# A change to a kernel

A Trainium2 kernel in raw Bass. Each change is traced through the code before it is run; then its result is given, and at the end why.

## The inputs

From the reference program:

~~~python
kernel_name = 'mk_audio_tower_d1_tok_audfeat512_r4_428c8b'
~~~

The reference program's inputs, by name, type and shape:

~~~text
x: float32 [16, 512, 128]
L0_tok_W0: float32 [128, 1024]
L0_tok_b0: float32 [128]
L0_tok_pos0: float32 [1, 127, 128]
L0_tok_W1: float32 [128, 2048]
L0_tok_b1: float32 [128]
L0_tok_pos1: float32 [1, 63, 128]
L0_tok_W2: float32 [128, 4096]
L0_tok_b2: float32 [128]
L0_tok_pos2: float32 [1, 31, 128]
L0_tok_scale_emb: float32 [3, 128]
L0_attn_w_qkv: float32 [384, 128]
L0_attn_w_agg: float32 [128, 128]
L0_attn_b_agg: float32 [128]
L0_ffn_expert_weights: float32 [1024, 2]
L0_ffn_expert_indices: int32 [1024, 2]
L0_ffn_w1: float32 [8, 128, 512]
L0_ffn_w2: float32 [8, 512, 128]
~~~

## The kernel

This version passes the check below. Parts that the changes do not touch are left out, as marked.

~~~python
from contextlib import ExitStack
import concourse.bass as bass
from concourse import mybir
F32 = mybir.dt.float32
F32R = mybir.dt.float32r
I32 = mybir.dt.int32
U32 = mybir.dt.uint32
ALU = mybir.AluOpType
ACT = mybir.ActivationFunctionType
AX_X = mybir.AxisListType.X
P = 128
BATCH, CTX = 16, 512
PATCHES = (8, 16, 32)
N_SCALE = tuple((CTX - p) // (p // 2) + 1 for p in PATCHES)
N_AT = (0, N_SCALE[0], N_SCALE[0] + N_SCALE[1])
N = sum(N_SCALE)
N0, N1 = P, N - P
TILE_N = (N0, N1)
NE = N + 1
TAPS = sum(PATCHES)
TAP_AT = (0, PATCHES[0], PATCHES[0] + PATCHES[1])
GROUP = 8
GROUPS = BATCH // GROUP
# ... lines 24 to 29 stand in the diff
FFN_B = -(-T_FFN // N)
FJ = 2 * FFN_B
COLS = FJ * TOP_K
def ffn_rows(b, t):
    return max(0, min(TILE_N[t], T_FFN - N * b - P * t))
# ... lines 35 to 42 stand in the diff
assert TILES_BEFORE[-1] == N_TILES
WT_PARTS = ((0, 4), (4, 8), (8, 16), (16, 24), (24, 32), (32, 40), (40, 48), (48, 56))
X_SUBS = (1, 1)
X_PARTS = tuple((g, 0, 128 * m, 128 * m + 128) for g in range(GROUPS) for m in range(4))
UNITS = tuple(u for g in range(GROUPS) for u in (
# ... lines 48 to 62 stand in the diff
def steps_of(u):
    scale, g, pieces = UNITS[u]
    return [(u, k, i, c) for i in range(len(pieces)) for k in range(3) for c in range(PATCHES[scale])]
LEFT = [s for u in range(FIRST, len(UNITS)) for s in steps_of(u)]
def unit_ends():
# ... lines 68 to 74 stand in the diff
                    ends[(c, half)] = s[0]
            at += much
    assert at == len(LEFT), (at, len(LEFT))
# ... lines 78 to 82 left out
def w_parts_for(scale):
    return 1 + max(n for n, (lo, hi) in enumerate(WT_PARTS) if lo < TAP_AT[scale] + PATCHES[scale])
def x_parts_for(scale, g, piece):
    first, n, b0, nb = piece
    end = (first + n - 1) * (PATCHES[scale] // 2) + PATCHES[scale]
# ... lines 88 to 94 stand in the diff
        def sem(name):
            return ctx.enter_context(nc.semaphore(name))
        x_of = (x0, x1)
        bias_sb = sb("bias_sb", [P, 6])
        comb = sb("comb", [P, N])
        wqkv_sb = sb("wqkv_sb", [P, 5, P])
        wagg_sb = sb("wagg_sb", [P, P])
        bagg_sb = sb("bagg_sb", [P, P])
        c_sb = sb("c_sb", [P, C_END])
# ... lines 104 to 126 left out
        o_sb = sb("o_sb", [P, 2, P])
        o_T = sb("o_T", [P, N])
# ... lines 129 to 139 stand in the diff
        lt_t = sb("lt_t", [P, EXPERTS, EXPERTS])
        base_e = sb("base_e", [P, EXPERTS])
        end_e = sb("end_e", [P, EXPERTS])
        base_s = sb("base_s", [P, EXPERTS])
        slot_f = sb("slot_f", [P, COLS])
        slot_u = sb("slot_u", [P, COLS], U32)
        te_t = sb("te_t", [P, N_TILES, EXPERTS])
        te_f = sb("te_f", [P, N_TILES])
        te_i = sb("te_i", [P, N_TILES], I32)
        zero = sb("zero", [P, P])
        stats2 = sb("stats2", [P, 2, 6])
# ... lines 151 to 159 stand in the diff
                nc.sbuf_tensor("x_hi1", x_shape(1), F32R) as x_hi1, \
                nc.sbuf_tensor("w_raw", [P, TAPS, P], F32) as w_raw, \
                nc.sbuf_tensor("w_hi", [P, TAPS, P], F32R) as w_hi:
            pass
        with nc.sbuf_tensor("x_lo0", x_shape(0), F32R) as x_lo0, \
                nc.sbuf_tensor("x_gap0", x_shape(0), F32), \
                nc.sbuf_tensor("x_lo1", x_shape(1), F32R) as x_lo1, \
# ... lines 167 to 169 left out
        x_raw, x_hi, x_lo = (x_raw0, x_raw1), (x_hi0, x_hi1), (x_lo0, x_lo1)
        w1_sb = sb("w1_sb", [P, EXPERTS, FFN])
# ... lines 172 to 190 stand in the diff
        zero_set, z_cleared = sem("zero_set"), sem("z_cleared")
        pads_set, psum_set = sem("pads_set"), sem("psum_set")
        consts_r = sem("consts_r")
        comb_ready = sem("comb_ready")
        w_hi_ready, w_lo_ready = sem("w_hi_ready"), sem("w_lo_ready")
        x_hi_ready, x_lo_ready = sem("x_hi_ready"), sem("x_lo_ready")
        tok_done, hT_ready = sem("tok_done"), sem("hT_ready")
        h_turned, h_ready = sem("h_turned"), sem("h_ready")
        stats_ready, mv_ready = sem("stats_ready"), sem("mv_ready")
        eps_added, rstd_ready, hb_ready = sem("eps_added"), sem("rstd_ready"), sem("hb_ready")
        z_ready, z_turned, zT_ready = sem("z_ready"), sem("z_turned"), sem("zT_ready")
        q_done, k_done, v_done = sem("q_done"), sem("k_done"), sem("v_done")
        q_hi_ready, q_ready = sem("q_hi_ready"), sem("q_ready")
        k_hi_ready, k_ready, v_ready = sem("k_hi_ready"), sem("k_ready"), sem("v_ready")
        s1_done, max_ready = sem("s1_done"), sem("max_ready")
        max_placed, nmaxT_ready = sem("max_placed"), sem("nmaxT_ready")
        s2_done, probs_ready = sem("s2_done"), sem("probs_ready")
        pv_done, o_raw_ready, o_turned = sem("pv_done"), sem("o_raw_ready"), sem("o_turned")
        rden_ready, o_ready, on_turned, oT_ready = (
            sem("rden_ready"), sem("o_ready"), sem("on_turned"), sem("oT_ready"))
# ... lines 211 to 224 stand in the diff
        def _(sp):
            def load_wt(n):
                lo, hi = WT_PARTS[n]
# ... lines 228 to 245 stand in the diff
            load_wt(1)
            load_x(2)
# ... lines 248 to 271 stand in the diff
            def store_h1(b):
# ... lines 273 to 287 stand in the diff
                    for i in range(2):
                        sp.wait_ge(scattered[i], 16 * TOP_K * len([b for b, t in FFN_TILES if b % 2 == i]))
                    sp.wait_ge(tok_done, len(UNITS))
# ... lines 291 to 303 stand in the diff
                    store_h1(c - 1)
            sp.wait_ge(final_out, 32)
            for i in range(2):
                sp.wait_ge(stored[i], 32 * len([b for b in range(FFN_B, BATCH) if b % 2 == i]))
        @block.gpsimd
# ... lines 309 to 320 stand in the diff
            def stage1(b):
                if b == 0:
                    pool.wait_ge(agg_in, 32)
                pool.wait_ge(mv_ready, b * 2 + 2)
                g.tensor_tensor(var_eps[:], mv[:, :, 1], eps_t[:], ALU.add).then_inc(eps_added, 1)
# ... lines 326 to 330 left out
                g.tensor_tensor(hb[:, b % 4], h_sb[:], bagg_sb[:].unsqueeze(1).to_broadcast([P, 2, P]),
                                ALU.add).then_inc(hb_ready, 1)
            def ffn_rstd(b):
                pool.wait_ge(mv2_ready, 2 * b + 2)
                g.tensor_tensor(var_eps2[:], mv2[:, :, 1], eps_t[:], ALU.add).then_inc(eps2_added, 1)
                pool.wait_ge(eps2_added, b + 1)
                g.tensor_tensor(rstd2[:], var_eps2[:], mhalf_t[:], ALU.pow).then_inc(rstd2_ready, 1)
            def scatter(b):
                pool.wait_ge(z2_ready, 2 * b + 2)
# ... lines 340 to 358 stand in the diff
                for i in range(lo, min(hi, ROUND_TILES[n])):
                    e = pool.value_load(te_i[0:1, TILES_BEFORE[n] + i:TILES_BEFORE[n] + i + 1],
                                        min_val=0, max_val=EXPERTS - 1)
                    if n:
                        pool.wait_ge(hid_done, TILES_BEFORE[n - 1] + i + 1)
                    g.tensor_copy(w1_now[:, i, :],
                                  w1_sb[:, bass.ds(e, 1), :].rearrange("p a f -> p (a f)")).then_inc(w1_ready, 1)
            for c in range(-2, BATCH):
                if 0 <= c - 2 < FFN_B:
                    scatter(c - 2)
# ... lines 369 to 385 stand in the diff
            def h_copy(b):
                act.wait_ge(h_turned, b + 1)
# ... lines 388 to 390 left out
                s.copy(h_sb[:], m_ps[:, 1, 0:2 * P].rearrange("p (t d) -> p t d", t=2)).then_inc(h_ready, 1)
            def zT_copy(b):
                act.wait_ge(z_turned, b + 1)
                s.copy(zT[:], m_ps[:, 2, 0:N]).then_inc(zT_ready, 1)
# ... lines 395 to 418 left out
            def gelu(n, i):
                if not (0 <= n < ROUNDS and i < ROUND_TILES[n]):
                    return
                act.wait_ge(hid_done, TILES_BEFORE[n] + i + 1)
# ... lines 423 to 426 left out
            def hi_w(n):
                lo, hi = WT_PARTS[n]
                act.wait_ge(wt_in[n], 16)
                s.copy(w_hi[:, lo:hi], w_raw[:, lo:hi]).then_inc(w_hi_ready, 1)
# ... lines 431 to 437 stand in the diff
            hi_w(1)
            hi_x(2)
            hi_x(3)
            hi_w(2)
            hi_w(3)
            hi_w(4)
# ... lines 444 to 449 stand in the diff
            hi_x(7)
            act.wait_ge(consts_in, 16)
# ... lines 452 to 482 left out
        def _(dve):
            v = nc.vector
            v.memset(m_ps[:], 0.0).then_inc(psum_set, 1)
            def hT_evac(u):
                scale, g, pieces = UNITS[u]
                bank = s_ps[:, u] if u < FIRST else e_ps
                dve.wait_ge(tok_done, u + 1)
                at = 0
                for i, (first, n, b0, nb) in enumerate(pieces):
                    a = UNIT_AT[scale] + first
                    size = GROUP // X_SUBS[g]
                    subs = max(1, nb // size)
                    ps = bank[:, at:at + n * nb].rearrange("p (s n b) -> p s b n", s=subs, n=n)
                    at += n * nb
                    ins = v.tensor_tensor(
                        hT[:, g, b0:b0 + nb, a:a + n].rearrange("p (s b) n -> p s b n", s=subs), ps,
                        comb[:, a:a + n].unsqueeze(1).unsqueeze(1).to_broadcast([P, subs, nb // subs, n]),
                        ALU.add)
                ins.then_inc(hT_ready, 1)
            def lo_w(n):
                lo, hi = WT_PARTS[n]
                dve.wait_ge(w_hi_ready, n + 1)
                v.tensor_tensor(w_lo[:, lo:hi], w_raw[:, lo:hi], w_hi[:, lo:hi].bitcast(F32),
                                ALU.subtract).then_inc(w_lo_ready, 1)
# ... lines 507 to 514 stand in the diff
                ins.then_inc(route, 1)
                dve.wait_ge(route, steps[0])
            def prepare_consts():
# ... lines 518 to 523 stand in the diff
                    v.tensor_scalar(cs, cs, bias_sb[:, i:i + 1], bias_sb[:, 3 + i:4 + i], ALU.add,
                                    ALU.add).then_inc(comb_ready, 1)
                for a in ahead:
# ... lines 527 to 557 stand in the diff
                                ALU.is_le)
                link(v.tensor_tensor(rank[:], rank[:], onehot[:], ALU.mult))
                v.tensor_reduce(te_f[:], te_t[:], AX_X, ALU.add)
                link(v.tensor_reduce(slot_f[:], rank[:], AX_X, ALU.add))
                v.tensor_copy(slot_u[:], slot_f[:])
                v.tensor_scalar(te_i[:], te_f[:], float(EXPERTS - 1), None, ALU.min).then_inc(routed, 1)
# ... lines 564 to 591 left out
            def maxima(b, blk):
                n = TILE_N[blk]
                dve.wait_ge(s1_done, 2 * b + blk + 1)
                for f in range(2):
                    src = s_ps[0:n, 2 * f:2 * f + 2, 0:2 * NE].rearrange("p t (u n) -> p t u n", u=2)[:, :, :, 0:N]
# ... lines 597 to 611 left out
            def residual(b):
# ... lines 613 to 620 left out
                v.tensor_tensor(dst, m_ps[:, 2, 0:2 * P].rearrange("p (t d) -> p t d", t=2),
                                hb[:, b % 4], ALU.add).then_inc(h1_ready, 1)
            def ffn_stats(b):
                dve.wait_ge(h1_ready, b + 1)
                for t in range(2):
                    v.bn_stats(stats2[:, t, :], h1k[:, b, t, :]).then_inc(stats2_ready, 1)
                dve.wait_ge(stats2_ready, 2 * b + 2)
                for t in range(2):
                    v.bn_aggr(mv2[:, t, :], stats2[:, t, :]).then_inc(mv2_ready, 1)
            def ffn_z(b):
                dve.wait_ge(rstd2_ready, b + 1)
# ... lines 632 to 663 stand in the diff
            lo_w(0)
            lo_w(1)
            lo_x(2)
# ... lines 667 to 686 stand in the diff
                if 0 <= c < BATCH:
                    maxima(c, 0)
                if (c - 1, 1) in UNIT_ENDS:
                    hT_evac(UNIT_ENDS[(c - 1, 1)])
# ... lines 691 to 694 left out
                y_evac(n - 1)
                if 0 <= c < BATCH:
# ... lines 697 to 702 stand in the diff
                    zsT_evac(n + 1)
                if 0 <= c + 1 < BATCH:
                    q_low(c + 1)
                if c + 2 < BATCH:
                    ln_stats(c + 2)
                if 0 <= c + 1 < BATCH:
# ... lines 709 to 724 stand in the diff
                scale, g, pieces = UNITS[u]
                first, n, b0, nb = pieces[i]
                st, t = PATCHES[scale] // 2, TAP_AT[scale] + c
                size = GROUP // X_SUBS[g]
# ... lines 729 to 744 stand in the diff
                    mm.then_inc(tok_done, 1)
            def tok_waits(u, k, i):
                scale, g, pieces = UNITS[u]
                if k == 0:
# ... lines 749 to 751 left out
                    pe.wait_ge(x_hi_ready, x_parts_for(scale, g, pieces[i]))
# ... lines 753 to 757 left out
            def tok_some(much):
                for _ in range(much):
                    u, k, i, c = left.pop(0)
                    if c == 0:
                        tok_waits(u, k, i)
                    tok(u, k, i, c)
# ... lines 764 to 779 left out
            def project_q(b):
# ... lines 781 to 783 left out
                for u in range(2):
                    mm = pe.matmul(m_ps[:, 0, u * N:(u + 1) * N], wqkv_sb[:, u, :], zT[:], start=True, stop=True)
                mm.then_inc(q_done, 1)
            def project_k(b):
# ... lines 788 to 791 left out
                for u in range(2):
                    mm = pe.matmul(m_ps[:, 1, u * N:(u + 1) * N], wqkv_sb[:, 2 + u, :], zT[:], start=True, stop=True)
# ... lines 794 to 799 left out
            def four(dst, a, b, blk, u, start, stop):
                n = TILE_N[blk]
                for t in range(HALF):
                    rs = slice(32 * t, 32 * t + 32)
                    mm = pe.matmul(dst[0:n, t, u * NE:(u + 1) * NE], a[rs, u, P * blk:P * blk + n],
                                   b[rs, u, :], start=start, stop=stop)
                return mm
            def s1(b, blk):
                if blk == 0:
                    pe.wait_ge(q_ready, b + 1)
                    pe.wait_ge(k_ready, b + 1)
                    if b:
# ... lines 812 to 818 stand in the diff
                for u in range(2):
                    four(s_ps, q, kh, blk, u, True, False)
                    mm = four(s_ps, q, kl, blk, u, False, True)
                mm.then_inc(s1_done, 1)
            def place_max(b):
# ... lines 824 to 826 left out
                for blk in range(2):
                    n = TILE_N[blk]
                    w = P if blk == 0 else NE - P
                    mm = pe.matmul(m_ps[:, 1, P * blk:P * blk + w], nmax[0:n, blk].rearrange("p t r -> p (t r)"),
                                   ident_r[0:n, 0:w], start=True, stop=True)
                mm.then_inc(max_placed, 1)
            def s2(b, blk):
                q, kh, kl = q_a[:, b % 2], k_hi[:, b % 2], k_lo[:, b % 2]
                if blk == 1:
                    pe.wait_ge(probs_ready, 4 * b + 2)
                n = TILE_N[blk]
                for u in range(2):
                    four(s_ps, kh, q, blk, u, True, False)
                    four(s_ps, kl, q, blk, u, False, False)
                    pe.wait_ge(nmaxT_ready, b + 1)
                    for t in range(HALF):
                        rs = slice(32 * t, 32 * t + 32)
                        mm = pe.matmul(s_ps[0:n, t, u * NE:(u + 1) * NE], sel_r[rs, u, 0:n], nmaxT[rs, :],
                                       start=False, stop=True)
                mm.then_inc(s2_done, 1)
            def pv(b):
                pe.wait_ge(probs_ready, b * 4 + 4)
                pe.wait_ge(v_ready, min(b + 2, BATCH))
                for r in range(2):
                    bank = m_ps[:, 0, r * N:(r + 1) * N]
                    for blk in range(2):
                        n = TILE_N[blk]
                        for t in range(HALF):
                            mm = pe.matmul(bank[32 * t:32 * t + 32, :], v_aug[0:n, b % 2, blk, HALF * r + t, :],
                                           probs[0:n, blk, t, r, 0:N], start=(blk == 0), stop=(blk == 1))
                mm.then_inc(pv_done, 1)
            def o_turn(b):
# ... lines 859 to 863 left out
                for t in range(2):
                    n = TILE_N[t]
                    for r in range(2):
                        mm = pe.transpose(m_ps[0:n, 2, 256 * t + P * r:256 * t + P * (r + 1)],
# ... lines 868 to 878 left out
            def zs_turn(n):
                if not 0 <= n < ROUNDS:
                    return
                pe.wait_ge(zs_in, 16 * (n + 1))
                if n:
                    pe.wait_ge(hidT_ready, TILES_BEFORE[n])
                else:
# ... lines 886 to 892 stand in the diff
                    return
                pe.wait_ge(zsT_ready, n + 1)
                pe.wait_ge(w1_ready, TILES_BEFORE[n] + i + 1)
                if i == 0:
                    pe.wait_ge(k_ready, min(E0 + n + 1, BATCH))
                elif i == 1:
                    if n:
                        pe.wait_ge(y_ready, n)
                else:
                    pe.wait_ge(hidT_ready, TILES_BEFORE[n] + i - 1)
                for c in range(FC):
                    mm = pe.matmul((e_ps if i % 2 else m_ps[:, 1])[:, c * P:(c + 1) * P],
                                   w1_now[:, i, c * P:(c + 1) * P], zsT[:, i, :], start=True, stop=True)
                mm.then_inc(hid_done, 1)
            def down(n, lo, hi):
                if not 0 <= n < ROUNDS:
                    return
                for i in range(lo, min(hi, ROUND_TILES[n])):
                    e = pe.value_load(te_i[0:1, TILES_BEFORE[n] + i:TILES_BEFORE[n] + i + 1],
                                      min_val=0, max_val=EXPERTS - 1)
                    if i == 0:
                        pe.wait_ge(hidT_ready, TILES_BEFORE[n + 1])
                        pe.wait_ge(zsT_ready, min(n + 2, ROUNDS))
                    for c in range(FC):
                        mm = pe.matmul(e_ps[:, i * P:(i + 1) * P], hidT[:, i, c, :],
                                       w2_sb[:, bass.ds(e, 1), c, :].rearrange("p a d -> p (a d)"),
                                       start=(c == 0), stop=(c == FC - 1))
# ... lines 920 to 932 stand in the diff
                            for i, at in enumerate((C_ONES, C_TRI)):
                                pe.matmul(e_ps[:, i * cols:(i + 1) * cols], c_sb[:, at:at + P], oh,
                                          start=True, stop=True).then_inc(counted, 1)
# ... lines 936 to 938 left out
            pe.wait_ge(wqkv_in, 16)
            pe.wait_ge(agg_in, 32)
# ... lines 941 to 947 stand in the diff
                    z_turn(c + 1)
# ... lines 949 to 967 left out
                    h_turn(c + 2)
# ... lines 969 to 977 stand in the diff
                    on_turn(c - 1)
                tok_some(p3)
# ... lines 980 to 991 left out
def constants(np):
# ... lines 993 to 996 left out
    c[:, C_IOTA:C_IOTA + COLS * EXPERTS] = np.tile(np.arange(EXPERTS), COLS)
    c[:, C_THR:C_THR + P] = np.tile(np.arange(16) * P, EXPERTS)
    c[:, C_LT:C_LT + 64] = np.tril(np.ones((EXPERTS, EXPERTS)), -1).reshape(-1)
    c[:, C_TILE:C_TILE + N_TILES * EXPERTS] = np.repeat(np.arange(N_TILES), EXPERTS)
# ... lines 1001 to 1010 stand in the diff
    from concourse.bass_utils import run_bass_kernel_spmd
    a = {k: np.asarray(v) for k, v in inputs.items()}
    xt = a["x"].transpose(2, 0, 1).reshape(P, GROUPS, GROUP, CTX)
# ... lines 1014 to 1020 stand in the diff
        "pos": np.concatenate([a[f"L0_tok_pos{i}"][0] for i in range(3)], axis=0).T,
        "bias": np.stack([a[f"L0_tok_b{i}"] for i in range(3)]
                         + [a["L0_tok_scale_emb"][i] for i in range(3)], axis=1),
        "wqkv": np.concatenate([twice, qkv[:, 2].reshape(P, 1, P)], axis=1),
# ... lines 1025 to 1034 stand in the diff
    aps = [nc.dram_tensor(k, v.shape, mybir.dt.from_np(v.dtype), kind="ExternalInput").ap() for k, v in arrays.items()]
    out = nc.dram_tensor("out", (BATCH, N, P), F32, kind="ExternalOutput").ap()
    build(nc, *aps, out)
    r = run_bass_kernel_spmd(nc, [arrays], core_ids=[0])
    return r.results[0]["out"]
~~~

## The check

Each version is built for the chip and then run in the instruction-level simulator with its race detector on. The run must end, and the outputs must be finite and agree with the reference within bounds. A version can fail by a data race, a semaphore race, a deadlock, NaN or inf, wrong values, a read of memory that it has not written, or a refusal by the build. The simulator fills memory that was never written with NaN and refuses most reads of bytes that still belong to an earlier tile.

## Change 1, to the kernel above

~~~diff
--- before.py
+++ after.py
@@ -24,6 +24,7 @@
 HEADS, DH = 8, 16
 HALF = HEADS // 2
 EPS = 1e-5
+PHASES = 4
 T_FFN, TOP_K, EXPERTS, FFN = 1024, 2, 8, 512
 FC = FFN // P
 N_TILES = T_FFN * TOP_K // P + EXPERTS - 1
@@ -35,8 +36,10 @@
 FFN_TILES = [(b, t) for b in range(FFN_B) for t in range(2) if ffn_rows(b, t)]
 def table(b, t):
     return FFN_B * t + b
+ROW = 132
+ID = P
 E0 = 7
-ROUND_TILES = (4, 4, 4, 4, 4, 3)
+ROUND_TILES = (3, 3, 3, 3, 3, 3, 3, 2)
 ROUNDS = len(ROUND_TILES)
 ROUND = max(ROUND_TILES)
 TILES_BEFORE = [sum(ROUND_TILES[:n]) for n in range(ROUNDS + 1)]
@@ -48,15 +51,16 @@
     (0, g, ((0, 63, 0, 8),)), (0, g, ((63, 64, 0, 8),)), (1, g, ((0, 63, 0, 8),)), (2, g, ((0, 31, 0, 8),))))
 FIRST = 4
 UNIT_AT = {0: 0, 1: 127, 2: 190}
-PLAN = {-2: (0, 12, 0, 0), -1: (4, 4, 0, 4), 0: (0, 12, 6, 6), 1: (0, 12, 6, 6), 2: (4, 8, 6, 6),
-        3: (0, 16, 8, 8), 4: (6, 10, 8, 8), 5: (6, 10, 8, 8)}
+PLAN = {-2: (0, 14, 0, 0, 0), -1: (2, 5, 0, 0, 3), 0: (0, 12, 2, 5, 5), 1: (0, 12, 2, 5, 5), 2: (4, 8, 2, 5, 5),
+        3: (0, 14, 4, 7, 7), 4: (6, 8, 4, 7, 7), 5: (6, 8, 4, 7, 7)}
 C_IDENT, C_TRI, C_ONES, C_IOTA = 0, P, 2 * P, 3 * P
 C_THR = C_IOTA + COLS * EXPERTS
 C_LT = C_THR + P
 C_TILE = C_LT + 64
 C_SGN = C_TILE + N_TILES * EXPERTS
 C_LOW = C_SGN + 1
-C_SEL = C_LOW + 1
+C_IDS = C_LOW + 1
+C_SEL = C_IDS + COLS
 C_END = C_SEL + 2 * P
 def piece_cols(piece):
     return piece[1] * piece[3]
@@ -68,7 +72,7 @@
     ends, at = {}, 0
     for c in sorted(PLAN):
         for half in range(2):
-            much = PLAN[c][2 * half] + PLAN[c][2 * half + 1]
+            much = sum(PLAN[c][2:] if half else PLAN[c][:2])
             for s in LEFT[at:at + much]:
                 if s == steps_of(s[0])[-1]:
                     assert s is LEFT[at + much - 1], (c, half, s)
@@ -88,7 +92,7 @@
     size = GROUP // X_SUBS[g]
     subs = range(b0 // size, (b0 + nb - 1) // size + 1)
     return 1 + max(m for m, (gg, sub, lo, hi) in enumerate(X_PARTS) if gg == g and sub in subs and lo < end)
-def build(nc, x0, x1, wt, pos, bias, wqkv, wagg, bagg, consts, ew, ei, w1, w2, out):
+def build(nc, x0, x1, wt, pos, bias, wqkv, wagg, bagg, consts, ew, ei, w1, w2, z0, out):
     with ExitStack() as ctx:
         def sb(name, shape, dt=F32):
             return ctx.enter_context(nc.sbuf_tensor(name, shape, dt))
@@ -129,11 +133,12 @@
         h1 = sb("h1", [P, 2, 2, P])
         h1k = sb("h1k", [P, FFN_B, 2, P])
         ew_sb = sb("ew_sb", [P, FJ, TOP_K])
+        idx_u = sb("idx_u", [P, N_TILES], U32)
+        counts = sb("counts", [P, 2, COLS, EXPERTS])
         ei_sb = sb("ei_sb", [P, FJ, TOP_K], I32)
         ei_f = sb("ei_f", [P, COLS])
         onehot = sb("onehot", [P, COLS, EXPERTS])
         ahead = [sb(f"ahead{i}", [P, 16 + COLS, EXPERTS]) for i in range(2)]
-        in_tile = sb("in_tile", [P, COLS, EXPERTS])
         rank = sb("rank", [P, COLS, EXPERTS])
         cmp_t = sb("cmp_t", [P, EXPERTS, 16])
         tiles_e = sb("tiles_e", [P, EXPERTS])
@@ -151,9 +156,9 @@
         mv2 = sb("mv2", [P, 2, 2])
         var_eps2 = sb("var_eps2", [P, 2])
         rstd2 = sb("rstd2", [P, 2])
-        z2 = sb("z2", [P, 2, 2, P])
+        z2 = sb("z2", [P, 2, 2, TOP_K, ROW])
         def x_shape(g):
-            return [P, X_SUBS[g], CTX, GROUP // X_SUBS[g]]
+            return [P, X_SUBS[g], PHASES, CTX // PHASES, GROUP // X_SUBS[g]]
         with nc.sbuf_tensor("x_raw0", x_shape(0), F32) as x_raw0, \
                 nc.sbuf_tensor("x_hi0", x_shape(0), F32R) as x_hi0, \
                 nc.sbuf_tensor("x_raw1", x_shape(1), F32) as x_raw1, \
@@ -172,19 +177,19 @@
         w2_sb = sb("w2_sb", [P, EXPERTS, FC, P])
         w1_now = sb("w1_now", [P, ROUND, FFN])
         hidT = sb("hidT", [P, ROUND, FC, P])
-        zs = sb("zs", [P, ROUND, P])
+        zs = sb("zs", [P, ROUND, ROW])
         zsT = sb("zsT", [P, ROUND, P])
         y_sb = sb("y_sb", [P, ROUND, P])
-        g_sb = sb("g_sb", [P, COLS, P])
+        g_sb = sb("g_sb", [P, FJ, TOP_K, P])
         s_ps = ctx.enter_context(nc.psum_tensor("s_ps", [P, 4, 512], F32))
         m_ps = ctx.enter_context(nc.psum_tensor("m_ps", [P, 3, 512], F32))
         e_ps = ctx.enter_context(nc.psum_tensor("e_ps", [P, 512], F32))
-        z_dram = nc.dram_tensor("z_slots", (N_TILES * P, P), F32, kind="Internal").ap()
-        y_dram = nc.dram_tensor("y_slots", (N_TILES * P, P), F32, kind="Internal").ap()
+        z_dram = nc.dram_tensor("z_slots", (N_TILES * P, ROW), F32, kind="Internal").ap()
+        y_dram = nc.dram_tensor("y_rows", (T_FFN * TOP_K + N_TILES * P, P), F32, kind="Internal").ap()
         ident = c_sb[:, C_IDENT:C_IDENT + P]
         consts_in, small_in = sem("consts_in"), sem("small_in")
         wqkv_in, agg_in = sem("wqkv_in"), sem("agg_in")
-        ei_set, idx_in, ew_in = sem("ei_set"), sem("idx_in"), sem("ew_in")
+        idx_in, ew_in = sem("idx_in"), sem("ew_in")
         x_in = [sem(f"x_in{m}") for m in range(len(X_PARTS))]
         wt_in = [sem(f"wt_in{s}") for s in range(len(WT_PARTS))]
         w1_in, w2_in = sem("w1_in"), sem("w2_in")
@@ -211,14 +216,16 @@
         agg_done, h1_ready = sem("agg_done"), sem("h1_ready")
         stored = [sem(f"stored{i}") for i in range(2)]
         route = sem("route")
-        onehot_ready, counted, routed = sem("onehot_ready"), sem("counted"), sem("routed")
+        onehot_ready, counted, counts_ready, routed = (
+            sem("onehot_ready"), sem("counted"), sem("counts_ready"), sem("routed"))
         stats2_ready, mv2_ready = sem("stats2_ready"), sem("mv2_ready")
         eps2_added, rstd2_ready, z2_ready = sem("eps2_added"), sem("rstd2_ready"), sem("z2_ready")
+        z2_twice, idx_ready = sem("z2_twice"), sem("idx_ready")
+        y_in = [sem(f"y_in{t}") for t in range(2)]
         scattered = [sem(f"scattered{i}") for i in range(2)]
         zs_in, zs_turned, zsT_ready = sem("zs_in"), sem("zs_turned"), sem("zsT_ready")
         w1_ready, hid_done, hidT_ready = sem("w1_ready"), sem("hid_done"), sem("hidT_ready")
         y_done, y_ready, y_out = sem("y_done"), sem("y_ready"), sem("y_out")
-        gathered = [sem(f"gathered{i}") for i in range(COLS // 4)]
         combined, final_out = sem("combined"), sem("final_out")
         block = ctx.enter_context(nc.Block())
         @block.sync
@@ -228,18 +235,8 @@
                 sp.dma_start(w_raw[:, lo:hi], wt[:, lo:hi]).then_inc(wt_in[n], 16)
             def load_x(m):
                 g, sub, lo, hi = X_PARTS[m]
-                sp.dma_start(x_raw[g][:, sub, lo:hi], x_of[g][:, sub, lo:hi]).then_inc(x_in[m], 16)
-            def load_ei():
-                sp.wait_ge(ei_set, 1)
-                whole = (FFN_B - 1) * N
-                for table_sb, dram, done in ((ei_sb, ei, idx_in), (ew_sb, ew, ew_in)):
-                    for t in range(2):
-                        n, last = TILE_N[t], ffn_rows(FFN_B - 1, t)
-                        sp.dma_start(table_sb[0:n, FFN_B * t:FFN_B * t + FFN_B - 1, :],
-                                     dram[0:whole].rearrange("(b n) k -> n b k", n=N)[P * t:P * t + n]
-                                     ).then_inc(done, 16)
-                        sp.dma_start(table_sb[0:last, FFN_B * t + FFN_B - 1, :],
-                                     dram[whole + P * t:whole + P * t + last, :]).then_inc(done, 16)
+                ms = slice(lo // PHASES, hi // PHASES)
+                sp.dma_start(x_raw[g][:, sub, :, ms], x_of[g][:, sub, :, ms]).then_inc(x_in[m], 16)
             load_wt(0)
             load_x(0)
             load_x(1)
@@ -248,24 +245,23 @@
             load_x(3)
             load_wt(2)
             load_wt(3)
-            sp.dma_start(c_sb[:], consts).then_inc(consts_in, 16)
+            load_wt(4)
+            load_wt(5)
             sp.dma_start(comb[:], pos).then_inc(small_in, 16)
             sp.dma_start(bias_sb[:], bias).then_inc(small_in, 16)
-            load_ei()
-            load_wt(4)
-            load_wt(5)
+            sp.dma_start(ei_sb[:], ei).then_inc(idx_in, 16)
+            sp.dma_start(c_sb[:], consts).then_inc(consts_in, 16)
             load_wt(6)
             load_wt(7)
+            sp.dma_start(wqkv_sb[:].rearrange("p w n -> p (w n)"), wqkv.rearrange("p w n -> p (w n)")).then_inc(wqkv_in, 16)
+            sp.dma_start(bagg_sb[:], bagg).then_inc(agg_in, 16)
+            sp.dma_start(wagg_sb[:], wagg).then_inc(agg_in, 16)
             load_x(4)
             load_x(5)
             load_x(6)
             load_x(7)
-            sp.dma_start(wqkv_sb[:].rearrange("p w n -> p (w n)"), wqkv.rearrange("p w n -> p (w n)")).then_inc(wqkv_in, 16)
-            sp.dma_start(bagg_sb[:], bagg).then_inc(agg_in, 16)
-            sp.dma_start(wagg_sb[:], wagg).then_inc(agg_in, 16)
-            sp.wait_ge(zero_set, 1)
-            sp.dma_start(z_dram.rearrange("(i p) d -> p i d", p=P),
-                         zero[:].unsqueeze(1).to_broadcast([P, N_TILES, P])).then_inc(z_cleared, 16)
+            sp.dma_start(ew_sb[:], ew).then_inc(ew_in, 16)
+            sp.dma_start(z_dram, z0).then_inc(z_cleared, 16)
             sp.wait_ge(tok_done, units_for(GROUP - 1))
             sp.dma_start(w1_sb[:], w1.rearrange("e h f -> h e f")).then_inc(w1_in, 16)
             sp.dma_start(w2_sb[:], w2.rearrange("e (c p) d -> p e c d", p=P)).then_inc(w2_in, 16)
@@ -273,15 +269,24 @@
                 sp.wait_ge(h1_ready, b + 1)
                 sp.dma_start(out[b][0:N0, :], h1[:, b % 2, 0, :]).then_inc(stored[b % 2], 16)
                 sp.dma_start(out[b][N0:N, :], h1[0:N1, b % 2, 1, :]).then_inc(stored[b % 2], 16)
-            def rows(dram, n):
-                return dram[TILES_BEFORE[n] * P:TILES_BEFORE[n + 1] * P, :].rearrange("(i p) d -> p i d", p=P)
             def load_zs(n):
                 if n:
                     sp.wait_ge(zs_turned, n)
-                sp.dma_start(zs[:, 0:ROUND_TILES[n], :], rows(z_dram, n)).then_inc(zs_in, 16)
-            def store_y(n):
-                sp.wait_ge(y_ready, n + 1)
-                sp.dma_start(rows(y_dram, n), y_sb[:, 0:ROUND_TILES[n], :]).then_inc(y_out, 16)
+                    sp.wait_ge(idx_ready, n)
+                sp.dma_start(zs[:, 0:ROUND_TILES[n], :],
+                             z_dram[TILES_BEFORE[n] * P:TILES_BEFORE[n + 1] * P, :].rearrange("(i p) d -> p i d", p=P)
+                             ).then_inc(zs_in, 16)
+            def load_y():
+                sp.wait_ge(y_out, 16 * N_TILES)
+                y = y_dram[0:T_FFN * TOP_K].rearrange("(n k) d -> n (k d)", k=TOP_K)
+                whole = (FFN_B - 1) * N
+                for t in range(2):
+                    n, last = TILE_N[t], ffn_rows(FFN_B - 1, t)
+                    g = g_sb[:, FFN_B * t:FFN_B * (t + 1)].rearrange("p b k d -> p b (k d)")
+                    sp.dma_start(g[0:n, 0:FFN_B - 1],
+                                 y[0:whole].rearrange("(b n) d -> n b d", n=N)[P * t:P * t + n]).then_inc(y_in[t], 16)
+                    sp.dma_start(g[0:last, FFN_B - 1],
+                                 y[whole + P * t:whole + P * t + last]).then_inc(y_in[t], 16)
             for c in range(BATCH + 1):
                 n = c - E0
                 if n == -1:
@@ -291,13 +296,12 @@
                     load_zs(0)
                 if n == 0:
                     load_zs(1)
-                if 0 < n <= ROUNDS:
-                    store_y(n - 1)
                 if 0 <= n < ROUNDS - 2:
                     load_zs(n + 2)
                 if c == BATCH:
-                    sp.wait_ge(combined, COLS)
+                    load_y()
                     for t in range(2):
+                        sp.wait_ge(combined, FFN_B * TOP_K * (t + 1))
                         sp.dma_start(out[0:FFN_B].rearrange("b n d -> n b d")[P * t:P * t + TILE_N[t]],
                                      h1k[0:TILE_N[t], :, t, :]).then_inc(final_out, 16)
                 if c > FFN_B:
@@ -309,12 +313,12 @@
         def _(pool):
             g = nc.gpsimd
             g.memset(zero[:], 0.0).then_inc(zero_set, 1)
-            g.memset(ei_sb[:], EXPERTS).then_inc(ei_set, 1)
             g.memset(eps_t[:], EPS)
             g.memset(mhalf_t[:], -0.5)
             for part in (q_a, k_hi, k_lo):
                 g.memset(part[:, :, :, N:NE].bitcast(F32), 0.0)
             g.memset(nmax[:].bitcast(F32), 0.0)
+            g.memset(z2[:], 0.0)
             g.memset(v_aug[:], 0.0).then_inc(pads_set, 1)
             pool.wait_ge(pads_set, 1)
             g.memset(v_aug[:, :, :, :, DH:DH + 1], 1.0).then_inc(pads_set, 1)
@@ -340,19 +344,27 @@
                 if b == 0:
                     pool.wait_ge(routed, 1)
                     pool.wait_ge(z_cleared, 16)
+                z = z2[:, b % 2]
+                g.tensor_copy(z[:, :, 1, 0:P], z[:, :, 0, 0:P]).then_inc(z2_twice, 1)
+                ids = c_sb[:, C_IDS:C_IDS + COLS].rearrange("p (t b k) -> p t b k", t=2, k=TOP_K)
+                g.tensor_copy(z[:, :, :, ID], ids[:, :, b, :]).then_inc(z2_twice, 1)
+                pool.wait_ge(z2_twice, 2 * b + 2)
                 for t in range(2):
                     n = ffn_rows(b, t)
                     for k in range(TOP_K):
                         col = table(b, t) * TOP_K + k
                         g.indirect_dma_start(
                             z_dram, bass.IndirectOffsetOnAxis(ap=slot_u[0:n, col:col + 1], axis=0),
-                            z2[0:n, b % 2, t, :], None).then_inc(scattered[b % 2], 16)
-            def gather(b, t, k):
-                n, col = ffn_rows(b, t), table(b, t) * TOP_K + k
-                g.indirect_dma_start(
-                    g_sb[0:n, col, :], None, y_dram,
-                    bass.IndirectOffsetOnAxis(ap=slot_u[0:n, col:col + 1], axis=0)
-                ).then_inc(gathered[col // 4], 16)
+                            z[0:n, t, k, :], None).then_inc(scattered[b % 2], 16)
+            def scatter_y(n):
+                if not 0 <= n < ROUNDS:
+                    return
+                pool.wait_ge(y_ready, n + 1)
+                pool.wait_ge(idx_ready, n + 1)
+                for i in range(ROUND_TILES[n]):
+                    at = TILES_BEFORE[n] + i
+                    g.indirect_dma_start(y_dram, bass.IndirectOffsetOnAxis(ap=idx_u[:, at:at + 1], axis=0),
+                                         y_sb[:, i, :], None).then_inc(y_out, 16)
             def fetch_w1(n, lo, hi):
                 if not 0 <= n < ROUNDS:
                     return
@@ -369,17 +381,13 @@
                 if c == E0 - 1:
                     pool.wait_ge(w1_in, 16)
                     pool.wait_ge(tok_done, len(UNITS))
+                scatter_y(c - E0 - 1)
                 fetch_w1(c - E0 + 1, 0, 2)
                 if c + 2 < BATCH:
                     stage1(c + 2)
                 fetch_w1(c - E0 + 1, 2, ROUND)
                 if 0 <= c - 1 < FFN_B:
                     ffn_rstd(c - 1)
-                if c == E0 + ROUNDS:
-                    pool.wait_ge(y_out, 16 * ROUNDS)
-                    for j in range(FJ):
-                        for k in range(TOP_K):
-                            gather(j % FFN_B, j // FFN_B, k)
         @block.scalar
         def _(act):
             s = nc.scalar
@@ -431,7 +439,12 @@
             def hi_x(m):
                 g, sub, lo, hi = X_PARTS[m]
                 act.wait_ge(x_in[m], 16)
-                s.copy(x_hi[g][:, sub, lo:hi], x_raw[g][:, sub, lo:hi]).then_inc(x_hi_ready, 1)
+                ms = slice(lo // PHASES, hi // PHASES)
+                s.copy(x_hi[g][:, sub, :, ms], x_raw[g][:, sub, :, ms]).then_inc(x_hi_ready, 1)
+            def counts_copy():
+                act.wait_ge(counted, 2)
+                s.copy(counts[:].rearrange("p a c e -> p (a c e)"),
+                       e_ps[:, 0:2 * COLS * EXPERTS]).then_inc(counts_ready, 1)
             hi_w(0)
             hi_x(0)
             hi_x(1)
@@ -444,6 +457,7 @@
             hi_w(5)
             hi_w(6)
             hi_w(7)
+            counts_copy()
             hi_x(4)
             hi_x(5)
             hi_x(6)
@@ -507,8 +521,9 @@
             def lo_x(m):
                 g, sub, lo, hi = X_PARTS[m]
                 dve.wait_ge(x_hi_ready, m + 1)
-                v.tensor_tensor(x_lo[g][:, sub, lo:hi], x_raw[g][:, sub, lo:hi],
-                                x_hi[g][:, sub, lo:hi].bitcast(F32), ALU.subtract).then_inc(x_lo_ready, 1)
+                ms = slice(lo // PHASES, hi // PHASES)
+                v.tensor_tensor(x_lo[g][:, sub, :, ms], x_raw[g][:, sub, :, ms],
+                                x_hi[g][:, sub, :, ms].bitcast(F32), ALU.subtract).then_inc(x_lo_ready, 1)
             steps = [0]
             def link(ins):
                 steps[0] += 1
@@ -518,6 +533,7 @@
                 dve.wait_ge(consts_in, 16)
                 v.tensor_copy(ident_r[:], ident).then_inc(consts_r, 1)
                 v.tensor_copy(sel_r[:].rearrange("p u n -> p (u n)"), c_sb[:, C_SEL:C_END]).then_inc(consts_r, 1)
+            def prepare_comb():
                 dve.wait_ge(small_in, 32)
                 for i in range(3):
                     cs = comb[:, N_AT[i]:N_AT[i] + N_SCALE[i]]
@@ -527,31 +543,31 @@
                     v.memset(a[:, 0:16, :], 0.0).then_inc(comb_ready, 1)
                 dve.wait_ge(comb_ready, 5)
             def route_onehot():
-                dve.wait_ge(idx_in, 64)
+                dve.wait_ge(idx_in, 16)
                 link(v.tensor_copy(ei_f[:], ei_sb[:].rearrange("p j k -> p (j k)")))
                 v.tensor_tensor(onehot[:], ei_f[:].unsqueeze(2).to_broadcast([P, COLS, EXPERTS]),
                                 c_sb[:, C_IOTA:C_IOTA + COLS * EXPERTS].rearrange("p (c e) -> p c e", e=EXPERTS),
                                 ALU.is_equal).then_inc(onehot_ready, 1)
-            def route_slots():
-                cols = COLS * EXPERTS
-                dve.wait_ge(counted, 2)
-                v.tensor_copy(in_tile[:].rearrange("p c e -> p (c e)"), e_ps[:, cols:2 * cols])
-                link(v.tensor_copy(ahead[0][:, 16:], e_ps[:, 0:cols].rearrange("p (c e) -> p c e", e=EXPERTS)))
+            def route_ahead():
+                dve.wait_ge(counts_ready, 1)
+                link(v.tensor_copy(ahead[0][:, 16:], counts[:, 0]))
                 at = 0
                 for d in (1, 2, 4, 8, 16):
                     link(v.tensor_tensor(ahead[1 - at][:, 16:], ahead[at][:, 16:],
                                          ahead[at][:, 16 - d:16 + COLS - d], ALU.add))
                     at = 1 - at
-                total = ahead[at][:, 15 + COLS, :]
+            def route_tiles():
+                total = ahead[1][:, 15 + COLS, :]
                 link(v.tensor_tensor(cmp_t[:], total.unsqueeze(2).to_broadcast([P, EXPERTS, 16]),
                                      c_sb[:, C_THR:C_THR + P].rearrange("p (e m) -> p e m", m=16), ALU.is_gt))
                 link(v.tensor_reduce(tiles_e[:], cmp_t[:], AX_X, ALU.add))
                 link(v.tensor_tensor(lt_t[:], tiles_e[:].unsqueeze(1).to_broadcast([P, EXPERTS, EXPERTS]),
                                      c_sb[:, C_LT:C_LT + 64].rearrange("p (e f) -> p e f", f=EXPERTS), ALU.mult))
                 link(v.tensor_reduce(base_e[:], lt_t[:], AX_X, ALU.add))
-                v.tensor_tensor(end_e[:], base_e[:], tiles_e[:], ALU.add)
-                v.tensor_scalar(base_s[:], base_e[:], float(P), None, ALU.mult)
-                link(v.tensor_tensor(rank[:], ahead[at][:, 15:15 + COLS, :], in_tile[:], ALU.add))
+                link(v.tensor_tensor(end_e[:], base_e[:], tiles_e[:], ALU.add))
+                link(v.tensor_scalar(base_s[:], base_e[:], float(P), None, ALU.mult))
+            def route_slots():
+                link(v.tensor_tensor(rank[:], ahead[1][:, 15:15 + COLS, :], counts[:, 1], ALU.add))
                 link(v.tensor_tensor(rank[:], rank[:], base_s[:].unsqueeze(1).to_broadcast([P, COLS, EXPERTS]), ALU.add))
                 v.tensor_tensor(te_t[:], end_e[:].unsqueeze(1).to_broadcast([P, N_TILES, EXPERTS]),
                                 c_sb[:, C_TILE:C_TILE + N_TILES * EXPERTS].rearrange("p (i e) -> p i e", e=EXPERTS),
@@ -632,32 +648,33 @@
                 if b >= 2:
                     dve.wait_ge(scattered[b % 2], 16 * TOP_K * 2 * (b // 2))
                 for t in range(2):
-                    v.tensor_scalar(z2[:, b % 2, t, :], h1k[:, b, t, :], mv2[:, t, 0:1], rstd2[:, t:t + 1],
+                    v.tensor_scalar(z2[:, b % 2, t, 0, 0:P], h1k[:, b, t, :], mv2[:, t, 0:1], rstd2[:, t:t + 1],
                                     ALU.subtract, ALU.mult).then_inc(z2_ready, 1)
-            def combine(lo, hi):
-                dve.wait_ge(ew_in, 64)
-                for col in range(lo, hi):
-                    j, k = col // TOP_K, col % TOP_K
-                    b, t = j % FFN_B, j // FFN_B
-                    n = ffn_rows(b, t)
-                    dve.wait_ge(gathered[col // 4], 64)
-                    if k:
-                        dve.wait_ge(combined, col)
-                    v.scalar_tensor_tensor(out=h1k[0:n, b, t, :], in0=g_sb[0:n, col, :], scalar=ew_sb[0:n, j, k:k + 1],
-                                           in1=h1k[0:n, b, t, :], op0=ALU.mult, op1=ALU.add).then_inc(combined, 1)
+            def combine(t):
+                dve.wait_ge(ew_in, 16)
+                dve.wait_ge(y_in[t], 32)
+                for k in range(TOP_K):
+                    for b in range(FFN_B):
+                        n, j = ffn_rows(b, t), table(b, t)
+                        if k:
+                            dve.wait_ge(combined, t * FFN_B * TOP_K + b + 1)
+                        v.scalar_tensor_tensor(out=h1k[0:n, b, t, :], in0=g_sb[0:n, j, k, :],
+                                               scalar=ew_sb[0:n, j, k:k + 1], in1=h1k[0:n, b, t, :],
+                                               op0=ALU.mult, op1=ALU.add).then_inc(combined, 1)
             def zsT_evac(n):
                 if not 0 <= n < ROUNDS:
                     return
                 m = ROUND_TILES[n]
                 dve.wait_ge(zs_turned, n + 1)
                 v.tensor_copy(zsT[:, 0:m, :].rearrange("p i s -> p (i s)"), e_ps[:, 0:m * P]).then_inc(zsT_ready, 1)
+                v.tensor_copy(idx_u[:, TILES_BEFORE[n]:TILES_BEFORE[n + 1]], zs[:, 0:m, ID]).then_inc(idx_ready, 1)
             def y_evac(n):
                 if not 0 <= n < ROUNDS:
                     return
                 m = ROUND_TILES[n]
                 dve.wait_ge(y_done, n + 1)
                 if n:
-                    dve.wait_ge(y_out, 16 * n)
+                    dve.wait_ge(y_out, 16 * TILES_BEFORE[n])
                 v.tensor_copy(y_sb[:, 0:m, :].rearrange("p i d -> p (i d)"), e_ps[:, 0:m * P]).then_inc(y_ready, 1)
             lo_x(0)
             lo_x(1)
@@ -667,20 +684,21 @@
             lo_x(3)
             lo_w(2)
             lo_w(3)
-            prepare_consts()
-            route_onehot()
+            prepare_comb()
             hT_evac(0)
             lo_w(4)
             lo_w(5)
+            prepare_consts()
+            route_onehot()
             lo_w(6)
             lo_w(7)
             hT_evac(1)
+            hT_evac(2)
+            route_ahead()
+            route_tiles()
             route_slots()
-            hT_evac(2)
             lo_x(4)
             lo_x(5)
-            lo_x(6)
-            lo_x(7)
             hT_evac(3)
             for c in range(-2, BATCH + 1):
                 n = c - E0
@@ -697,6 +715,8 @@
                     maxima(c, 1)
                 if (c, 0) in UNIT_ENDS:
                     hT_evac(UNIT_ENDS[(c, 0)])
+                if c == BATCH:
+                    combine(0)
                 if c - 1 >= 0:
                     norm(c - 1)
                 if n >= 0:
@@ -709,16 +729,17 @@
                     k_low(c + 1)
                 if c + 2 < BATCH:
                     ln_z(c + 2)
+                if c == -1:
+                    lo_x(6)
+                    lo_x(7)
                 if 0 <= c + 1 < BATCH:
                     v_copy(c + 1)
                 if c - 1 >= 0:
                     residual(c - 1)
                 if 0 <= c - 1 < FFN_B:
                     ffn_stats(c - 1)
-                if c == BATCH - 2:
-                    combine(0, COLS // 5 * 2)
-                if c == BATCH - 1:
-                    combine(COLS // 5 * 2, COLS)
+                if c == BATCH:
+                    combine(1)
         @block.tensor
         def _(pe):
             def tok(u, k, i, c):
@@ -729,16 +750,16 @@
                 s0, subs = b0 // size, max(1, nb // size)
                 w_part = w_lo if k == 2 else w_hi
                 x_part = x_lo[g] if k == 1 else x_hi[g]
-                q0 = first * st + c
+                m0, step = (first * st + c) // PHASES, st // PHASES
                 at = sum(piece_cols(p) for p in pieces[:i])
                 bank = s_ps[:, u] if u < FIRST else e_ps
-                qs = slice(q0, q0 + (n - 1) * st + 1, st)
+                ms = slice(m0, m0 + (n - 1) * step + 1, step)
                 if subs == 1:
                     dst = bank[:, at:at + n * nb].rearrange("p (n b) -> p n b", n=n)
-                    src = x_part[:, s0, qs, :]
+                    src = x_part[:, s0, c % PHASES, ms, :]
                 else:
                     dst = bank[:, at:at + n * nb].rearrange("p (s n b) -> p s n b", s=subs, n=n)
-                    src = x_part[:, s0:s0 + subs, qs, :]
+                    src = x_part[:, s0:s0 + subs, c % PHASES, ms, :]
                 mm = pe.matmul(dst, w_part[:, t, :], src,
                                start=(k == 0 and c == 0), stop=(k == 2 and c == PATCHES[scale] - 1))
                 if (u, k, i, c) == steps_of(u)[-1]:
@@ -812,7 +833,7 @@
                         pe.wait_ge(probs_ready, 4 * b)
                     else:
                         pe.wait_ge(hT_ready, FIRST)
-                        pe.wait_ge(routed, 1)
+                        pe.wait_ge(counts_ready, 1)
                 else:
                     pe.wait_ge(max_ready, 4 * b + 2)
                 q, kh, kl = q_a[:, b % 2], k_hi[:, b % 2], k_lo[:, b % 2]
@@ -886,7 +907,7 @@
                     pe.wait_ge(hT_ready, len(UNITS))
                     pe.wait_ge(w2_in, 16)
                 for i in range(ROUND_TILES[n]):
-                    mm = pe.transpose(e_ps[:, i * P:(i + 1) * P], zs[:, i, :], ident)
+                    mm = pe.transpose(e_ps[:, i * P:(i + 1) * P], zs[:, i, 0:P], ident)
                 mm.then_inc(zs_turned, 1)
             def hidden(n, i):
                 if not (0 <= n < ROUNDS and i < ROUND_TILES[n]):
@@ -920,13 +941,13 @@
                     if i == ROUND_TILES[n] - 1:
                         mm.then_inc(y_done, 1)
             pe.wait_ge(zero_set, 1)
-            for _ in range(12):
+            for _ in range(16):
                 pe.matmul(e_ps[:, 0:P], zero[:], zero[:], start=True, stop=True)
             for u in range(FIRST):
                 for s in steps_of(u):
                     if s[3] == 0:
                         tok_waits(*s[0:3])
-                        if u == 2 and s[1:3] == (2, 0):
+                        if u == 3 and s[1:3] == (0, 0):
                             pe.wait_ge(consts_in, 16)
                             pe.wait_ge(onehot_ready, 1)
                             oh, cols = onehot[:].rearrange("p c e -> p (c e)"), COLS * EXPERTS
@@ -941,7 +962,7 @@
             for c in range(-2, BATCH + 1):
                 n = c - E0
                 here, ahead1, ahead2, behind = 0 <= c < BATCH, 0 <= c + 1 < BATCH, c + 2 < BATCH, c - 1 >= 0
-                p1, p2, p3, p4 = PLAN.get(c, (0, 0, 0, 0))
+                p1, p2, pm, p3, p4 = PLAN.get(c, (0, 0, 0, 0, 0))
                 if here:
                     s1(c, 0)
                 if ahead1:
@@ -969,9 +990,11 @@
                 tok_some(p2)
                 if here:
                     place_max(c)
-                    s2(c, 0)
                 if n >= 0:
                     zs_turn(n + 1)
+                tok_some(pm)
+                if here:
+                    s2(c, 0)
                 if ahead1:
                     project_k(c + 1)
                 if behind:
@@ -1001,10 +1024,24 @@
     lower = np.arange(P) % 32 >= DH
     c[:, C_SGN] = np.where(lower, -1.0, 1.0)
     c[:, C_LOW] = np.where(lower, 1.0, 0.0)
+    for b, t in FFN_TILES:
+        token = N * b + P * t + np.arange(P)
+        for k in range(TOP_K):
+            c[:, C_IDS + table(b, t) * TOP_K + k] = token * TOP_K + k
     for t in range(HALF):
         for u in range(2):
             c[32 * t + u, C_SEL + P * u:C_SEL + P * (u + 1)] = 1.0
     return c
+def by_table(np, a, rest):
+    out = np.full((P, FJ, TOP_K), rest, a.dtype)
+    for b, t in FFN_TILES:
+        n, at = ffn_rows(b, t), N * b + P * t
+        out[0:n, table(b, t)] = a[at:at + n]
+    return out
+def free_slots(np):
+    rows = np.zeros((N_TILES * P, ROW), np.float32)
+    rows[:, ID] = T_FFN * TOP_K + np.arange(N_TILES * P)
+    return rows
 def kernel(**inputs):
     import numpy as np
     import concourse.bacc as bacc
@@ -1014,7 +1051,7 @@
     qkv = a["L0_attn_w_qkv"].T.reshape(P, 3, HEADS, DH)
     twice = np.repeat(qkv[:, 0:2].reshape(P, 2, 2, HALF, 1, DH), 2, axis=4).reshape(P, 4, P)
     arrays = {
-        **{f"x{g}": xt[:, g].reshape(P, X_SUBS[g], GROUP // X_SUBS[g], CTX).transpose(0, 1, 3, 2)
+        **{f"x{g}": xt[:, g].reshape(P, X_SUBS[g], GROUP // X_SUBS[g], CTX // PHASES, PHASES).transpose(0, 1, 4, 3, 2)
            for g in range(GROUPS)},
         "wt": np.concatenate([a[f"L0_tok_W{i}"].reshape(P, p, P).transpose(2, 1, 0)
                               for i, p in enumerate(PATCHES)], axis=1),
@@ -1025,10 +1062,11 @@
         "wagg": a["L0_attn_w_agg"].T,
         "bagg": np.broadcast_to(a["L0_attn_b_agg"][None, :], (P, P)),
         "consts": constants(np),
-        "ew": a["L0_ffn_expert_weights"],
-        "ei": a["L0_ffn_expert_indices"],
+        "ew": by_table(np, a["L0_ffn_expert_weights"], 0),
+        "ei": by_table(np, a["L0_ffn_expert_indices"], EXPERTS),
         "w1": a["L0_ffn_w1"],
         "w2": a["L0_ffn_w2"],
+        "z0": free_slots(np),
     }
     arrays = {k: np.ascontiguousarray(v) for k, v in arrays.items()}
     nc = bacc.Bacc("TRN2", target_bir_lowering=False, num_devices=1)
~~~

### Trace

1. Hunks in order.
- `PHASES=4`, `ROW=132`, `ID=128`; `ROUND_TILES` becomes 3×7+2, ROUNDS=8, ROUND=3; `PLAN` has five fields; `C_IDS` added; `unit_ends` sums changed.
- New input `z0`; new `idx_u`, `counts`; `in_tile` gone; `z2`, `zs`, `z_dram` widened to ROW; `y_dram` has 2048+2944 rows; x gets a phase axis.
- Semaphores: `ei_set`, `gathered` gone; `counts_ready`, `z2_twice`, `idx_ready`, `y_in` new.
- SP: loads reordered, `ei`/`ew` one DMA each, `z_dram` from `z0`, `load_zs` waits `idx_ready`, `store_y` replaced by `load_y`.
- Pool: `z2` memset, copies in `scatter`, `scatter_y`.
- ACT: `counts_copy` from `e_ps`.
- DVE: routing split, `combine(t)` at c=16, `idx_u` copy, `lo_x(6,7)` moved to c=-1.
- PE: phase indexing, count matmuls moved to u=3, `s1` waits `counts_ready`, `zs_turn` and `tok_some(pm)` before `s2(c,0)`.
- Host: ids, tables, free slots.

2. Constants. N_SCALE=(127,63,31), N=221, N1=93, FFN_B=5, FJ=10, COLS=20, N_TILES=23=21+2. `ffn_rows(4,1)`=1024-884-128=12, so all ten tiles exist. The last round n=7 falls at c=14, `scatter_y(7)` at c=15 (Pool's last trip), `y_evac(7)` at c=15.

3. PLAN. Units 4..7 have 24, 24, 48, 96 steps. Sums per c: 14, 10, 24, 24, 24, 32, 32, 32 = 192. Half boundaries: 14, 14, 21, 24 (unit 4 ends, c=-1 half 1), 36, 48 (unit 5), 60, 72, 84, 96 (unit 6), 110, 128, …, 192 (unit 7). Every unit ends at the end of a second half, so the assert holds.

4. Phase indexing. st is 4, 8 or 16, so `first*st` is a multiple of 4 and the phase is `c % 4`. Host layout: ctx = m*4+phase, transposed to (phase, m, b), matching `x_shape`. Unit (0, first 63, n 64), c=7: m0=(252+7)//4=64, last m=127, in range. Each part covers m 32m'..32m'+32, the same context span.

5. Does the late `lo_x(6)`, `lo_x(7)` deadlock? Unit 4 (first 0, n 63) ends at 256, needing parts up to 6 in count, so `lo_x(5)` suffices. Unit 5 begins at c=0 with p2; its k=1 steps need `x_lo_ready` 8, given at DVE c=-1. DVE at c=-1 depends only on PE work of c≤-1 (`hT_evac(4)` comes at c=0). No cycle.

6. `counts_copy` order. ACT waits `counted` 2 after `hi_w(7)`. PE reaches the count matmuls at u=3, k=0, after `tok_waits`, which needs `w_hi_ready` 8 and x parts ≤4, all issued before `counts_copy`. `onehot_ready` comes from DVE after `lo_w(5)`; before it stands `hT_evac(0)`, needing unit 0 only. Unit 2 (taps 8..24) needs `lo_w(3)`, issued earlier. `route_ahead` waits `counts_ready` after `hT_evac(2)`; `lo_w(6,7)` for unit 3 precede it. No cycle.

7. Who next writes `e_ps` after ACT reads it? The wait `counts_ready` sits in `s1(0,0)`, at c=0. But `tok_some(p2)` with p2=14 at c=-2 writes unit 4 into `e_ps` earlier. The passing code had the same placement with `routed` in `s1` and p2=12 at c=-2, so an order through other waits must be traced. Unit 4, k=0: `pe.wait_ge(x_hi_ready, x_parts_for(...))` = 6, which needs `hi_x(5)` complete. On ACT `counts_copy()` stands before `hi_x(4)`. The Trainium skill, "PSUM — Partial Sum Buffer", states the ScalarE queue is strict FIFO; it does not state that completion of a later copy implies the earlier read has ended. A second chain exists: DVE `route_ahead` waits `counts_ready`, then `hT_evac(3)` and the c=-2 work follow. Whether PE waits on any of these before its first unit-4 step lies in lines 764 to 779, left out. `h_turn(0)` needs `hT` of units 0..3, which come from `hT_evac(3)` after `route_ahead`, and `h_turn(c + 2)` is printed before `tok_some(p2)` with p1=0 at c=-2. The printed order fits a closed chain.

8. `comb_ready` wait now lies in `prepare_comb`, before `hT_evac(0)` and covers the `ahead` memsets. `route_tiles`: five doubling steps end with at=1, matching `ahead[1]`. `end_e` and `base_s` are now linked. `c_sb` reads follow `consts_in` in `prepare_consts`.

9. `z2`. Pool memset precedes the `v_aug` memset carrying `pads_set`, which Pool waits on; DVE's first `ffn_z` waits `rstd2_ready`, from Pool later. The two copies in `scatter` write columns 0:128 of k=1 and column 128, disjoint; the first reads after `z2_ready` 2b+2. Column 128 of slot b%2 is rewritten at b while scatter b-2 may read it? `ffn_z(b)` waits `scattered` 64·(b//2) before raising `z2_ready`, so it is ordered. `c_sb` on Pool is covered through `routed`. `z2_twice` 2b+2 guards the DMAs.

10. `zs`, `idx_u`. `load_zs(n)` overwrites `zs` after `zs_turned` n and `idx_ready` n. The `idx_u` copy reads `zs` after `zs_turned` n+1, which follows `zs_in`. Values up to 4991 convert exactly; `y_dram` has 4992 rows; ids are unique: tokens 0..2047, free slots 2048 and up.

11. `y_sb` and `y_out`. `scatter_y(n)` waits `y_ready` n+1. `y_evac(n)` waits 16·TILES_BEFORE[n]. Can increments of round n meet that wait? Those are issued only after `y_ready` n+1, raised by this same evac, so the count is the full total. Pool trip c issues `scatter_y(c-8)` first; DVE `y_evac(c-8)` at the same c needs `down` from PE trip c-1, whose `w1_now` fetches Pool issued at c-2 or before c. No cycle. `load_y` waits 16·23, the total.

12. Tail. SP at c=16: `load_y`, then waits `combined` 10 and 20, then `store_h1(15)`. DVE c=16: `combine(0)`, `norm(15)`, `residual(15)`, `combine(1)`. `residual(15)` may need `stored[1]` of b=13, stored at c=14. `store_h1(14)` at c=15 precedes. `combine` k=1 waits `t*10+b+1`, the k=0 write of the same b. The `y_in[t]` wait is the full 32. `g_sb` rows read are 0:n, all loaded; every token row 2·token+k of `y_dram` was scattered. The store of t=0 reads only `h1k[:, :, 0]`, while `combine(1)` writes t=1.

13. `zs_turn(n+1)` before `s2(c,0)`. It waits `hidT_ready` TILES_BEFORE[n+1], all gelus of round n. If ACT issues a gelu of round n after an exp needing `s2_done` of (c,0), a cycle forms. ACT's loop (lines 452 to 482) is left out. With ROUND cut to 3, only i=0..2 are needed; where those are issued is not printed. `pm` is nonzero only for c≤5, so token steps and `zs_turn` never share `e_ps` in one trip. With half 0 never ending a unit, `pm` adds no evac dependency.

14. Space: `counts` 1280 B, `z2` +2176 B, `in_tile` −640 B, ROUND buffers shrink by over 4 KiB; no net growth.

15. No printed line leads to a certain fault. The riskiest new access is ACT's read of `e_ps` in `counts_copy` against unit 4's matmuls, ordered through `dve.wait_ge(counts_ready, 1)` ahead of `hT_evac(3)` and the `x_hi_ready` 6 wait. Second is the possible cycle of step 13, which rests on unprinted lines. The forecast is a pass.

Verdict before the run: it passes the check (chance of passing: 62 in 100).

### Result

The version passed the check.

## Why change 1 passed

A near version failed with a data race:

~~~text
RaceCondition: Single-core race (core 0)
WRITE(y_rows) without proper synchronization with prior op WRITE(y_rows) that updates y_out to 112, but this WRITE only waited on y_out >= 96. Both are SDMA packets (numbered per (queue, engine) ring, over the whole run, in the order their producers registered them): prior is packet #26 on SWDGE queue 0 (qPoolDynamic) engine 15; current is packet #28 on SWDGE queue 0 (qPoolDynamic) engine 15: same ring (engine 15), but no packet from #26 up to (not including) #28 carries DMB or WB, and a bit on the later packet itself orders nothing before it. Remedy: DMB or WB on the earlier packet (or one be [cut]
[cut]
~~~

From that version to this one (the hunks that bear on the fault; 4 others are left out):

~~~diff
--- before.py
+++ after.py
@@ -186,5 +186,5 @@
         e_ps = ctx.enter_context(nc.psum_tensor("e_ps", [P, 512], F32))
         z_dram = nc.dram_tensor("z_slots", (N_TILES * P, ROW), F32, kind="Internal").ap()
-        y_dram = nc.dram_tensor("y_rows", (T_FFN * TOP_K + P, P), F32, kind="Internal").ap()
+        y_dram = nc.dram_tensor("y_rows", (T_FFN * TOP_K + N_TILES * P, P), F32, kind="Internal").ap()
         ident = c_sb[:, C_IDENT:C_IDENT + P]
         consts_in, small_in = sem("consts_in"), sem("small_in")
@@ -262,7 +262,5 @@
             load_x(7)
             sp.dma_start(ew_sb[:], ew).then_inc(ew_in, 16)
-            sp.wait_ge(zero_set, 2)
-            sp.dma_start(z_dram.rearrange("(i p) d -> p i d", p=P),
-                         zero[:].unsqueeze(1).to_broadcast([P, N_TILES, ROW])).then_inc(z_cleared, 16)
+            sp.dma_start(z_dram, z0).then_inc(z_cleared, 16)
             sp.wait_ge(tok_done, units_for(GROUP - 1))
             sp.dma_start(w1_sb[:], w1.rearrange("e h f -> h e f")).then_inc(w1_in, 16)
@@ -325,6 +323,4 @@
             pool.wait_ge(pads_set, 1)
             g.memset(v_aug[:, :, :, :, DH:DH + 1], 1.0).then_inc(pads_set, 1)
-            pool.wait_ge(consts_in, 16)
-            g.tensor_copy(zero[:, ID:ID + 1], c_sb[:, C_IDS + COLS:C_IDS + COLS + 1]).then_inc(zero_set, 1)
             def stage1(b):
                 if b == 0:
@@ -1029,5 +1025,4 @@
     c[:, C_SGN] = np.where(lower, -1.0, 1.0)
     c[:, C_LOW] = np.where(lower, 1.0, 0.0)
-    c[:, C_IDS + COLS] = T_FFN * TOP_K + np.arange(P)
     for b, t in FFN_TILES:
         token = N * b + P * t + np.arange(P)
@@ -1044,4 +1039,8 @@
         out[0:n, table(b, t)] = a[at:at + n]
     return out
+def free_slots(np):
+    rows = np.zeros((N_TILES * P, ROW), np.float32)
+    rows[:, ID] = T_FFN * TOP_K + np.arange(N_TILES * P)
+    return rows
 def kernel(**inputs):
     import numpy as np
@@ -1068,4 +1067,5 @@
         "w1": a["L0_ffn_w1"],
         "w2": a["L0_ffn_w2"],
+        "z0": free_slots(np),
     }
     arrays = {k: np.ascontiguousarray(v) for k, v in arrays.items()}
~~~

The weakest place is `scatter_y`. Each round issues up to three indirect DMAs into `y_dram` back to back, each writing all 128 rows of a tile, free slots included, with no wait between them. By the Trainium skill, "DMA: Bandwidth & Descriptors", one queue or engine does not order two DMAs; only the completion semaphore does. These writes are safe only if no two name the same row, and the code ensures it: `rows[:, ID] = T_FFN * TOP_K + np.arange(N_TILES * P)` gives each of the 2944 slots its own spare row, 2048 to 4991, `sp.dma_start(z_dram, z0)` loads them, and `y_dram` has 4992 rows. Filled slots carry `token * TOP_K + k`, 0 to 2047, once each.

The near version broadcast one `zero` row set with ids `T_FFN * TOP_K + np.arange(P)` to all 23 tiles, so free slots on the same partition of different tiles shared a row. Its message shows two writes of `y_rows`: the later waited for `y_out` 96 (six tiles, rounds 0 and 1), the earlier raises it to 112, so both likely belong to round 2, the earlier being its first tile. The shared rows lie above the 2048 that `load_y` reads; the effect on a chip is not run.

The trace in hindsight. Step 10 decided it: "ids are unique: tokens 0..2047, free slots 2048 and up", with 4992 rows. It gave uniqueness as a range fact and did not tie it to the unordered DMAs within one round of `scatter_y`; step 15 ranked `counts_copy` as riskiest. Step 14 is true in "ROUND buffers shrink by over 4 KiB; no net growth", though its list omits two small items: `z2` grows 4224−2048 = 2176 B as stated, the ROUND buffers shrink 2048+2048+464+512+512 = 5584 B, and the omitted `idx_u` and `C_IDS` columns of `c_sb` add 92 B and 80 B; the conclusion stands. Steps 7, 12 and 13 rested on left-out lines; the pass settles the `e_ps` order and the `zs_turn` cycle for the simulator.

To carry over. When a change scatters whole tiles, padding rows included, with several indirect DMAs that have no wait between them, check that every destination index, the dummy ones too, is unique across all DMAs that can be in flight together.
